# A change to a kernel

A Trainium2 kernel in raw Bass. Each change is traced through the code before it is run; then its result is given, and at the end why.

## The inputs

From the reference program:

~~~python
kernel_name = 'mk_xattn_ffn_d1_seqx_r4_b34ea5'
~~~

The reference program's inputs, by name, type and shape:

~~~text
x: float32 [8, 256, 256]
ctx_1024: float32 [8, 77, 256]
L0_xattn_ln_gamma: float32 [256]
L0_xattn_ln_beta: float32 [256]
L0_xattn_w_q: float32 [256, 1024]
L0_xattn_w_kv: float32 [256, 2048]
L0_xattn_w_out: float32 [1024, 256]
L0_xattn_b_out: float32 [256]
L0_xattn_gate: float32 [1]
L0_ffn_w_gate: int32 [768, 256]
L0_ffn_w_up: int32 [768, 256]
L0_ffn_w_down: int32 [256, 768]
~~~

## The kernel

This version passes the check below. Parts that the changes do not touch are left out, as marked.

~~~python
from contextlib import ExitStack
import concourse.bass as bass
from concourse import mybir
F32 = mybir.dt.float32
F32R = mybir.dt.float32r
I32 = mybir.dt.int32
ACT = mybir.ActivationFunctionType
ALU = mybir.AluOpType
AXIS_X = mybir.AxisListType.X
P = 128
BANK = 512
HEADS = 16
EPS = 1e-5
RSQRT_SEED = 0x5F3759DF
HOISTED = 2
MISC_BANKS = (6, 7, 3)
SCORE_BANKS = (0, 1, 2)
LAST_BANKS = (1, 2, 4, 5, 0, 7)
LAST_X1T_BANKS = (0, 6)
LAST_DOWN_BANKS = (3, 6)
PE_ORDER = "T0 S2 T1 X1T S3 V0 XT G0 G1 G2 T2 G3 S0 T3 G4 G5 V1 S1 O0 O1 D0 D1".split()
DVE_ORDER = "LN1 M2 LN Z2 X1 M3 O0 H0 Z3 H1 H2 M0 H3 H4 O1 Z0 H5 M1 R0 Z1 R1 AG Y0 Y1".split()
ACT_ORDER = "Ta C0 C1 E2 X1 O0 X WO t0 t1 E3 t2 h0 C2 Tb t3 h1 C3 h2 t4 E0 h3 O1 h4 t5 h5 E1".split()
POOL_ORDER = "P2 Ta X h0 P3 B WO h1 h2 h3 h4 Tb P0 h5 P1 XS2".split()
SP_ORDER = "RES V LN WD OUT".split()
PE_END = "O0.7 O1.7 xa D0.7 ga0 ga1 ga2 ga3 ga4 ga5 xb D1.7 gb0 gb1 gb2 gb3 gb4 gb5 da db".split()
ACT_END = "xa ta0 ta1 ha0 ta2 ha1 ta3 ha2 ta4 ha3 ta5 xb ha4 tb0 ha5 tb1 hb0 tb2 hb1 tb3 hb2 tb4 hb3 tb5 hb4 hb5".split()
DVE_END = ("R0.7 na0 na1 na2 na3 na4 na5 na6 na7 na8 na9 na10 na11 la R1.7 xa nb0 nb1 nb2 Y0.7 nb3 nb4 Ha0 nb5 nb6 Ha1 nb7 nb8 Ha2 "
           "nb9 nb10 nb11 lb Ha3 Ha4 xb Ha5 Hb0 Y1.7 Hb1 Hb2 Hb3 Hb4 Hb5 ya yb").split()
POOL_END = "ha0 ha1 ha2 ha3 ha4 ha5 hb0 hb1 hb2 hb3 hb4 hb5".split()
PE_START = "v0 XT v1 v2 v3 S0 v4 FL S1 v5 v6 v7 v8 v9".split()
ACT_START = "Ta X v0 v1 v2 v3 Tb v4 E0 v5 TG E1 v6 v7 v8 v9".split()
DVE_START = "LN B0 B1 B2 BC M0 BR s4 M1 Z0 Z1 s5 s6 s7 BI".split()
POOL_START = "XS F0 F1 F2 Ta X Tb P0 P1".split()
ACT_TS = "1 3 5 6 8 10 12 13 15".split()
STATS_AFTER = "k2 w0 w1 k3 k4 w2 t2 t3".split()
V_BANKS = (4, 5, None, 2, 3, 4, 5, 4, 3, None)
FIRST_X = 4
CTX_FIRST = 3
WARM_UP = (8, 2)
EXACT = 4096.0
QUANT = 1.0 / 127.0
def xattn_ffn_kernel(nc, x, ctx_in, ln_gamma, ln_beta, w_q, w_kv, w_out, b_out, gate,
                     w_gate, w_up, w_down, out):
    B, S, D = x.shape
    K = ctx_in.shape[1]
    INNER = w_q.shape[1]
    DH = INNER // HEADS
    HID = w_gate.shape[0]
    DC = D // P
    NT = S // P
    IC = INNER // P
    FC = HID // P
    HK = HEADS * K
    HG = HEADS // 2
    HB = HG // 2
    CR = B * K
    RC = (CR + P - 1) // P
    HALF = B // 2
    HC = HALF * K
    SCALE = DH ** -0.5
    NU = 2 * NT
    GK = HG * K
    BK = HB * K
    Q = NT * P
    WP = 4
    WK_AT = (0, 1, 2, 4, 6, IC)
    VS = 4
    LN_STEPS = 2 + 9
    X_STEPS = 4 + 12
# ... lines 71 to 74 left out
    v_scratch = nc.dram_tensor("v_scratch", (CR, INNER), F32, kind="Internal").ap()
    whole, weights_in, parts_in, before_loop = ExitStack(), ExitStack(), ExitStack(), ExitStack()
    with whole:
        def sem(name):
            return whole.enter_context(nc.semaphore(name))
        def sb(name, shape, dt=F32, where=whole):
            return where.enter_context(nc.sbuf_tensor(name, shape, dt))
# ... lines 82 to 109 left out
        wg = sb("wg", [P, DC, HID], F32R)
        wu = sb("wu", [P, DC, HID], F32R)
        wd = sb("wd", [P, FC, D], F32R)
# ... lines 113 to 147 left out
        h_hi = sb("h_hi", [P, FC, Q], F32R)
        h_lo = sb("h_lo", [P, FC, Q], F32R)
# ... lines 150 to 164 left out
        ps = whole.enter_context(nc.psum_tensor("ps", [P, 8, BANK], F32))
# ... lines 166 to 177 left out
        s_float = [sem(f"{n}_made_float") for n in ("wg", "wu", "wd")]
        s_large = [sem(f"largest_of_{n}") for n in ("wg", "wu", "wd")]
        s_row, s_rows = sem("largest_of_a_partition"), sem("largest_of_partitions_transposed")
        s_flag = sem("inexact_flag_step")
        s_wf = [sem(f"{n}_in_place") for n in ("wg", "wu", "wd")]
# ... lines 183 to 186 left out
        xt_done, x2t_done, gu_done = sem("xt_done"), sem("x2t_done"), sem("gu_done")
        down_done, proj_done = sem("down_done"), sem("proj_done")
        max_done, sub_done, sum_done, rec_done = sem("max_done"), sem("sub_done"), sem("sum_done"), sem("rec_done")
        olo_done, x2lo_done, gated, hid_done = sem("olo_done"), sem("x2lo_done"), sem("gated"), sem("hid_done")
        x1_done, stat_done, ln_step, x1hat_done = sem("x1_done"), sem("stat_done"), sem("ln_step"), sem("x1hat_done")
# ... lines 192 to 195 left out
        thi_done, tanh_done, hhi_done = sem("thi_done"), sem("tanh_done"), sem("hhi_done")
        x2hi_done, xn_done, xnhi_done = sem("x2hi_done"), sem("xn_done"), sem("xnhi_done")
        probs_done, tlo_done, hlo_done = sem("probs_done"), sem("tlo_done"), sem("hlo_done")
        xres_biased, xnlo_done = sem("xres_biased"), sem("xnlo_done")
        shared = [n for n in PE_ORDER if n in ("X1T", "XT", "G0", "G1", "G2", "G3", "G4", "G5", "D0", "D1", "O0", "O1")]
        bank = {n: MISC_BANKS[i % len(MISC_BANKS)] for i, n in enumerate(shared)}
# ... lines 202 to 220 left out
        def wait(eng, s, value):
            if isinstance(value, int) and value <= 0:
                return
            eng.wait_ge(s, value)
# ... lines 225 to 253 left out
        def job_of(token):
            if token[0] == "v":
                return first_v + int(token[1:])
# ... lines 257 to 264 left out
        holder, before = {}, []
# ... lines 266 to 268 left out
        def evacuated(eng, n):
            if n in by_act:
                eng.wait_ge(s_act, by_act[n])
            if n in by_dve:
                eng.wait_ge(s_dve, by_dve[n])
        def residual_of(b, ago=0):
            return stream[:, (b + ago) % 2]
        def x_room(b):
            return x_ln[:] if b == 0 else x_rooms[:, (b - 1) % 4 * NT:((b - 1) % 4 + 1) * NT, :]
        def score_bank(b, u, r):
            return SCORE_BANKS[(2 * NU * b + 2 * u + r) % len(SCORE_BANKS)]
        def last(b):
            return isinstance(b, int) and b == B
        def hid_of(b, f):
            return t_all[:, 0, f, 0:Q] if last(b) else hid[:, f % 2, :]
        def tanh_of(b, f):
            return t_all[:, 1, f, 0:Q] if last(b) else tanh_g[:, f % 2, :]
        def gate_up_psum(b, f):
            return ps[:, LAST_BANKS[f], :] if last(b) else ps[:, bank[f"G{f}"], :]
        def tile(t):
            return slice(t * P, (t + 1) * P)
        def count_in_tile(t, f):
            return FC * (B - 1) + FC * t + f + 1
        def down_psum(b, t):
            return ps[:, LAST_DOWN_BANKS[t] if last(b) else bank[f"D{t}"], 0:D]
        def x1t_psum(t):
            return ps[:, LAST_X1T_BANKS[t], 0:DC * P].rearrange("p (c q) -> p c q", c=DC)
        def rows(r):
            return min(P, CR - r * P)
        def psum_of(n):
            j, b = jobs[n], banks_of(n)[0]
            if j[0] == "ctx":
                return ps[:, b, 0:DC * P].rearrange("p (c r) -> p c r", c=DC)[:, :, 0:rows(j[1])]
            if j[0] == "v":
                return ps[0:rows(j[1]), b, :]
            if j[0] == "k":
                return ps[:, b:b + 2, 0:HC]
            if j[0] == "t":
                return ps[:, b:b + 2, 0:HC].rearrange("p e (b k) -> p e b k", k=K)
            return ps[:, b, :].rearrange("p (c r) -> p c r", c=2)
        def v_slot(r):
            return r if r < VS else VS - 2
        def target(n):
            j = jobs[n]
            if j[0] == "v":
                return v_out[0:rows(j[1]), v_slot(j[1]), j[2] * BANK:(j[2] + 1) * BANK]
            if j[0] == "wg":
                return wg_t[:, :, j[1] * 2 * P:(j[1] + 1) * 2 * P]
            if j[0] == "wu":
                return wu_t[:, :, j[1] * 2 * P:(j[1] + 1) * 2 * P]
            if j[0] == "wd":
                return wd_t[:, 2 * j[1]:2 * j[1] + 2, :]
            return t_all[:, j[3], j[2] * HALF:(j[2] + 1) * HALF,
                         2 * j[1] * K:2 * (j[1] + 1) * K].rearrange("p b (e k) -> p e b k", e=2)
        def parts(n):
            j = jobs[n]
            if j[0] == "ctx":
                cols = slice(j[1] * P, j[1] * P + rows(j[1]))
                return [(psum_of(n), ct_hi[:, :, cols], ct_lo[:, :, cols])]
            if j[0] == "k":
                return [(psum_of(n), kt_hi[:, j[1], :].rearrange("p (n c) -> p n c", n=2),
                         kt_lo[:, j[1], :].rearrange("p (n c) -> p n c", n=2))]
            pairs = slice(2 * j[1], 2 * j[1] + 2)
            return [(psum_of(n), wqt_hi[:, pairs, :], wqt_lo[:, pairs, :])]
        def rsqrt(step, r, v, half, tmp):
            tt = nc.gpsimd.tensor_tensor
            n = v.shape[1]
            step(tt(half, v, consts[:, 1, 0:n], ALU.mult))
            step(nc.gpsimd.tensor_scalar(r.bitcast(I32), v.bitcast(I32), -0.5, RSQRT_SEED, ALU.mult, ALU.add))
            for _ in range(3):
                step(tt(tmp, r, r, ALU.mult))
                step(tt(tmp, tmp, half, ALU.mult))
                step(tt(tmp, tmp, consts[:, 2, 0:n], ALU.add))
                step(tt(r, tmp, r, ALU.mult))
        def start(order, stages):
            for name in order:
                part, fn, *args = stages.get(name, (None, None))
                if part == "start":
                    fn(*args)
                elif part == "next":
                    fn(0, *args)
                else:
                    stages["job"](job_of(name))
        def finish(order, stages):
            for token in order:
                name, _, b = token.partition(".")
                part, fn, *args = stages[name]
                if b:
                    fn(int(b), *args)
                else:
                    fn(*args)
        def body(order, stages, b, now=True, ffn=True, nxt=True, later=()):
# ... lines 361 to 374 left out
        def first_round(order, stages):
            body(order, stages, 0, ffn=False)
        def other_rounds(order, stages, later=()):
            for b in range(1, B - 1):
                body(order, stages, b)
            body(order, stages, B - 1, nxt=False, later=later)
# ... lines 381 to 383 left out
            def weights_in_place(i):
                if i == 1:
                    sp.wait_ge(s_wol, 1)
                if i == 2:
                    sp.wait_ge(s_ln, 2 * X_STEPS)
                for f in range(FC // 2):
                    evacuated(sp, first_f + i * FC // 2 + f)
                sp.dma_start((wg, wu, wd)[i][:].bitcast(F32), (wg_t, wu_t, wd_t)[i][:]).then_inc(s_wf[i], 16)
            def load_res(b):
                if isinstance(b, int) and b == 0:
                    sp.wait_ge(s_job, last_v + 1)
                if isinstance(b, int) and b == 1:
                    sp.wait_ge(s_wf[0], 16)
                if not (isinstance(b, int) and b < 2):
                    sp.wait_ge(y_out, 16 * (b - 1))
                sp.dma_start(residual_of(b), x_dram[:, b]).then_inc(xres_in, 16)
            def load_ln(n):
                if n < B:
                    sp.wait_ge(xhat_done, NT * n)
                    sp.dma_start(x_ln[:], x_dram[:, n]).then_inc(xln_in, 16)
            def store(b):
                if last(b):
                    for t in range(NT):
                        sp.wait_ge(y_done, NT * (b - 1) + t + 1)
                        sp.dma_start(out_dram[:, b - 1, t], residual_of(b, 1)[:, t]).then_inc(y_out, 16)
                    return
                sp.wait_ge(y_done, NT * b)
                sp.dma_start(out_dram[:, b - 1], residual_of(b, 1)).then_inc(y_out, 16)
            def load_v(n):
                if isinstance(n, int) and n == 1:
                    weights_in_place(0)
                    weights_in_place(1)
                    for s in s_vrow:
                        sp.wait_ge(s, 16)
                wait(sp, pv_done, NU * n)
                sp.dma_start(v[:], v_scratch.rearrange("(b k) n -> b k n", k=K)[n]).then_inc(v_in, 16)
# ... lines 420 to 429 left out
            def load_room(b):
                sp.dma_start(x_room(b), x_dram[:, b]).then_inc(s_xs[(b - 1) % 4], 16)
# ... lines 432 to 465 left out
        def _(pe):
# ... lines 467 to 542 left out
            def warm_up(at, times):
                for _ in range(times):
                    mm(ps[:, at, 0:P], ident[:], ident[:], start=True, stop=True)
            def transpose_largest():
                pe.wait_ge(s_row, 1)
                pe.wait_ge(xn_done, DC)
                nc.tensor.transpose(ps[0:1, bank["XT"], 0:P], largest_row[:], ident[:]).then_inc(s_rows, 1)
# ... lines 550 to 555 left out
            def claim(b, name):
                if isinstance(b, int) and b < 0:
                    return
                user = last_user(b, name)
                if user:
                    pe.wait_ge(*user)
# ... lines 562 to 626 left out
            def transpose_x1(b):
                pe.wait_ge(x1hat_done, NT * b)
                for c in range(DC):
                    for t in range(NT):
                        ins = nc.tensor.transpose(ps[:, bank["X1T"], c * Q + t * P:c * Q + (t + 1) * P],
                                                  x1_hat[:, t, c * P:(c + 1) * P], ident[:])
                ins.then_inc(x2t_done, 1)
            def transpose_x1_tile(t):
                pe.wait_ge(x1hat_done, NT * (B - 1) + t + 1)
                if t == 1:
                    pe.wait_ge(x1_done, NT * B)
                for c in range(DC):
                    ins = nc.tensor.transpose(x1t_psum(t)[:, c, :], x1_hat[:, t, c * P:(c + 1) * P], ident[:])
                ins.then_inc(x2t_done, 1)
            def whole(ap, general):
                return ap.bitcast(F32) if general else ap
            def gate_up(b, f, general):
                if f == 0:
                    pe.wait_ge(s_wf[0], 16)
                    pe.wait_ge(s_wf[1], 16)
                    pe.wait_ge(x2hi_done, b)
                claim(b, f"G{f}")
                fs = slice(f * P, (f + 1) * P)
                o = gate_up_psum(b, f)
                for w, at in ((wg, 0), (wu, Q)):
                    for x2 in (x2_hi, x2_lo):
                        if f == 0 and at == 0 and x2 is x2_lo:
                            pe.wait_ge(x2lo_done, b)
                        for c in range(DC):
                            ins = mm(o[:, at:at + Q], whole(w[:, c, fs], general), whole(x2[:, c, :], general),
                                     start=x2 is x2_hi and c == 0, stop=x2 is x2_lo and c == DC - 1)
                ins.then_inc(gu_done, 1)
            def gate_up_tile(t, f, general):
                if f == 0:
                    pe.wait_ge(x2hi_done, B + t)
                if t == 1:
                    pe.wait_ge(hid_done, count_in_tile(0, f))
                elif LAST_BANKS[f] == bank["D0"]:
                    pe.wait_ge(y_done, NT * (B - 2) + 1)
                fs = slice(f * P, (f + 1) * P)
                o = gate_up_psum(B, f)
                for w, at in ((wg, t * P), (wu, Q + t * P)):
                    for x2 in (x2_hi, x2_lo):
                        if f == 0 and w is wg and x2 is x2_lo:
                            pe.wait_ge(x2lo_done, B + t)
                        for c in range(DC):
                            ins = mm(o[:, at:at + P], whole(w[:, c, fs], general), whole(x2[:, c, tile(t)], general),
                                     start=x2 is x2_hi and c == 0, stop=x2 is x2_lo and c == DC - 1)
                ins.then_inc(gu_done, 1)
            def down_tile(t, general):
                if t == 0:
                    pe.wait_ge(y_done, NT * (B - 1))
                o = ps[:, LAST_DOWN_BANKS[t], 0:D]
                for f in range(FC):
                    pe.wait_ge(hhi_done, count_in_tile(t, f))
                    mm(o, whole(h_hi[:, f, tile(t)], general), whole(wd[:, f, :], general), start=f == 0, stop=False)
                    pe.wait_ge(hlo_done, count_in_tile(t, f))
                    ins = mm(o, whole(h_lo[:, f, tile(t)], general), whole(wd[:, f, :], general), start=False, stop=f == FC - 1)
                ins.then_inc(down_done, 1)
            def down(b, t, general):
                if t == 0:
                    pe.wait_ge(s_wf[2], 16)
                claim(b, f"D{t}")
                o = ps[:, bank[f"D{t}"], 0:D]
                ts = slice(t * P, (t + 1) * P)
                for f in range(FC):
                    if t == 0:
                        pe.wait_ge(hhi_done, FC * (b - 1) + f + 1)
                    mm(o, whole(h_hi[:, f, ts], general), whole(wd[:, f, :], general), start=f == 0, stop=False)
                    if t == 0:
                        pe.wait_ge(hlo_done, FC * (b - 1) + f + 1)
                    ins = mm(o, whole(h_lo[:, f, ts], general), whole(wd[:, f, :], general), start=False, stop=f == FC - 1)
                ins.then_inc(down_done, 1)
            def project(b, t):
                if isinstance(b, int) and b == 0 and t == 0:
# ... lines 702 to 714 left out
            def stages_of(general):
                stages = {"X1T": ("ffn", transpose_x1), "XT": ("next", transpose_x)}
                for u in range(NU):
                    stages[f"S{u}"] = ("next" if u < HOISTED else "now", scores, u)
                    stages[f"T{u}"] = ("now", transpose_probs, u // NT, u % NT)
                for t in range(NT):
                    stages[f"V{t}"] = ("now", values, t)
                    stages[f"D{t}"] = ("ffn", down, t, general)
                    stages[f"O{t}"] = ("now", project, t)
                for f in range(FC):
                    stages[f"G{f}"] = ("ffn", gate_up, f, general)
                stages["job"], stages["fill"] = job, lambda name: job(stand_in[name])
                for t in range(NT):
                    stages["x" + "ab"[t]] = ("start", transpose_x1_tile, t)
                    stages["d" + "ab"[t]] = ("start", down_tile, t, general)
                    for f in range(FC):
                        stages["g" + "ab"[t] + str(f)] = ("start", gate_up_tile, t, f, general)
                stages["FL"] = ("start", transpose_largest)
                return stages
            start(PE_START, stages_of(False))
            pe.wait_ge(s_flag, 2)
            inexact_here = pe.value_load(inexact[0:1, 0:1])
            with pe.If(inexact_here > 0):
                first_round(PE_ORDER, stages_of(True))
                other_rounds(PE_ORDER, stages_of(True), PE_END)
                finish(PE_END, stages_of(True))
            with pe.Else():
                first_round(PE_ORDER, stages_of(False))
                other_rounds(PE_ORDER, stages_of(False), PE_END)
                finish(PE_END, stages_of(False))
        @block.scalar
        def _(act):
            def copy(n):
                act.wait_ge(s_job, n + 1)
                if n < first_t:
                    for part in parts(n):
                        ins = nc.scalar.copy(part[1], part[0])
                    ins.then_inc(s_act, 1)
                else:
                    if jobs[n][0] == "v" and jobs[n][1] == VS:
                        act.wait_ge(s_vrow[v_slot(VS)], 16)
                    nc.scalar.copy(target(n), psum_of(n)).then_inc(s_act, 1)
            def wk_part(i):
                cols = slice(WK_AT[i] * P, WK_AT[i + 1] * P)
                act.wait_ge(s_wk[WK_AT[i] * WP // IC], 16)
                nc.scalar.copy(wk_hi[:, :, cols], wk_raw[:, :, cols]).then_inc(s_wkh, 1)
            def wout_hi():
                act.wait_ge(s_in["wo"], 16)
                act.wait_ge(s_job, last_v + 1)
                nc.scalar.copy(wo_hi[:], wo_raw[:]).then_inc(s_woh, 1)
# ... lines 765 to 773 left out
            def tanh_of_gate():
                act.wait_ge(s_in["small"], 64)
                nc.scalar.activation(tgate[:], tgate[:], ACT.Tanh).then_inc(s_tgate, 1)
            def exponentials(b, u):
                act.wait_ge(sub_done, 2 * (NU * b + u + 1))
                nc.scalar.activation(probs[:, u, :], probs[:, u, :], ACT.Exp, scale=SCALE).then_inc(exp_done, 1)
# ... lines 780 to 803 left out
            def split_t(n, g):
                if isinstance(n, int) and n == 0:
                    act.wait_ge(s_job, last_t + 1)
                    act.wait_ge(s_dve, max(by_dve[m] for m in by_dve if m <= last_t))
                    act.wait_ge(s_act, max(by_act[m] for m in by_act if m <= last_t))
                if not (isinstance(n, int) and n == 0):
                    act.wait_ge(scores_done, 2 * (NU * (n - 1) + NT * (g + 1)))
                    act.wait_ge(tlo_done, 2 * (n - 1) + g + 1)
                nc.scalar.copy(t_hi[:, :, g * GK:(g + 1) * GK],
                               t_all[:, :, n, g * GK:(g + 1) * GK]).then_inc(thi_done, 1)
            def affine_x(n):
# ... lines 815 to 820 left out
                for c in range(DC):
                    nc.scalar.activation(xn[:, c, :], ps[:, bank["XT"], c * Q:(c + 1) * Q], ACT.Identity,
                                         scale=gamma[:, c:c + 1], bias=beta[:, c:c + 1]).then_inc(xn_done, 1)
                act.wait_ge(xn_done, DC * (n + 1))
                if not (isinstance(n, int) and n == 0):
                    act.wait_ge(scores_done, 2 * NU * n)
                nc.scalar.copy(xn_hi[:], xn[:]).then_inc(xnhi_done, 1)
            def split_x2(b):
                act.wait_ge(x2t_done, b)
                nc.scalar.copy(x2_hi[:], ps[:, bank["X1T"], :].rearrange("p (c q) -> p c q", c=DC)).then_inc(x2hi_done, 1)
            def split_x2_tile(t):
                act.wait_ge(x2t_done, B + t)
                nc.scalar.copy(x2_hi[:, :, tile(t)], x1t_psum(t)).then_inc(x2hi_done, 1)
            def tanh_tile(t, f):
                act.wait_ge(gu_done, count_in_tile(t, f))
                nc.scalar.activation(tanh_of(B, f)[:, tile(t)], gate_up_psum(B, f)[:, tile(t)], ACT.Tanh,
                                     scale=QUANT / 2).then_inc(tanh_done, 1)
            def split_h_tile(t, f):
                act.wait_ge(hid_done, count_in_tile(t, f))
                nc.scalar.copy(h_hi[:, f, tile(t)], hid_of(B, f)[:, tile(t)]).then_inc(hhi_done, 1)
            def tanh(b, f):
                act.wait_ge(gu_done, FC * (b - 1) + f + 1)
                if f >= 2:
                    act.wait_ge(gated, FC * (b - 1) + f - 1)
                nc.scalar.activation(tanh_of(b, f), gate_up_psum(b, f)[:, 0:Q], ACT.Tanh,
                                     scale=QUANT / 2).then_inc(tanh_done, 1)
            def split_h(b, f):
                if b == 1 and f == 0:
                    act.wait_ge(s_wf[2], 16)
                act.wait_ge(hid_done, FC * (b - 1) + f + 1)
                nc.scalar.copy(h_hi[:, f, :], hid_of(b, f)).then_inc(hhi_done, 1)
            stages = {"X1": ("ffn", split_x2), "X": ("next", affine_x),
                      "Ta": ("next", split_t, 0), "Tb": ("next", split_t, 1)}
# ... lines 854 to 857 left out
                stages[f"O{g}"] = ("now", copy_o, g)
            for f in range(FC):
                stages[f"t{f}"] = ("ffn", tanh, f)
                stages[f"h{f}"] = ("ffn", split_h, f)
            for t in range(NT):
                stages["x" + "ab"[t]] = ("start", split_x2_tile, t)
                for f in range(FC):
                    stages["t" + "ab"[t] + str(f)] = ("start", tanh_tile, t, f)
                    stages["h" + "ab"[t] + str(f)] = ("start", split_h_tile, t, f)
            stages["job"], stages["WO"], stages["TG"] = copy, ("first", wout_hi), ("start", tanh_of_gate)
            start(ACT_START, stages)
            first_round(ACT_ORDER, stages)
            other_rounds(ACT_ORDER, stages, ACT_END)
            finish(ACT_END, stages)
        @block.gpsimd
        def _(pool):
            nc.gpsimd.memset(ident[:], 0.0).then_inc(s_ident0, 1)
            pool.wait_ge(s_ident0, 1)
            nc.gpsimd.affine_select(out=ident[:], in_=ident[:], compare_op=ALU.not_equal, fill=1.0,
                                    base=0, pattern=[[-1, P]], channel_multiplier=1).then_inc(s_ident, 1)
            for i, value in enumerate((EPS, -0.5, 1.5)):
                nc.gpsimd.memset(consts[:, i, :], value).then_inc(consts_set, 1)
            for i in range(len(WK_AT) - 1):
                cols = slice(WK_AT[i] * P, WK_AT[i + 1] * P)
                pool.wait_ge(s_wkh, i + 1)
                nc.gpsimd.tensor_tensor(wk_lo[:, :, cols], wk_raw[:, :, cols], wk_hi[:, :, cols].bitcast(F32),
                                        ALU.subtract).then_inc(s_wkl, 1)
            pool.wait_ge(s_in["wv"], 16)
            nc.gpsimd.tensor_copy(wv_hi, wv_raw[:]).then_inc(s_wvh, 1)
            pool.wait_ge(s_wvh, 1)
            nc.gpsimd.tensor_tensor(wv_lo, wv_raw[:], wv_hi.bitcast(F32), ALU.subtract).then_inc(s_wvl, 1)
            steps = [0]
            def step(ins):
                steps[0] += 1
                ins.then_inc(s_ln, 1)
                if steps[0] % X_STEPS > 0:
                    pool.wait_ge(s_ln, steps[0])
            def x_scales(first, end):
                pool.wait_ge(consts_set, 3)
                pool.wait_ge(s_aggr, NT * end)
                at = slice(NT * first, NT * end)
                step(nc.gpsimd.tensor_copy(mean1[:, at], mv1[:, at, 0]))
                step(nc.gpsimd.tensor_scalar(var1[:, at], mv1[:, at, 1], 1.0 + EPS, EPS * EPS, ALU.mult, ALU.add))
                rsqrt(step, rstd1[:, at], var1[:, at], half1[:, at], tmp1[:, at])
                assert steps[0] % X_STEPS == 0
            def to_float(i):
                name, raw = (("wg", wg_raw), ("wu", wu_raw), ("wd", wd_raw))[i]
                pool.wait_ge(s_in[name], 16)
                nc.gpsimd.tensor_copy(raw[:], raw[:].bitcast(I32)).then_inc(s_float[i], 1)
            def wout_lo():
                pool.wait_ge(s_woh, 1)
                nc.gpsimd.tensor_tensor(wo_lo[:], wo_raw[:], wo_hi[:].bitcast(F32), ALU.subtract).then_inc(s_wol, 1)
            def normalise(b, u):
                pool.wait_ge(rec_done, NU * b + u + 1)
                p = probs[:, u, :].rearrange("p (h k) -> p h k", k=K)
                nc.gpsimd.tensor_tensor(p, p, total[:, u, :].unsqueeze(2).to_broadcast([P, HG, K]),
                                        ALU.mult).then_inc(probs_done, 1)
            def split_t(n, g):
                pool.wait_ge(thi_done, 2 * n + g + 1)
                cols = slice(g * GK, (g + 1) * GK)
                nc.gpsimd.tensor_tensor(t_lo[:, :, cols], t_all[:, :, n, cols], t_hi[:, :, cols].bitcast(F32),
                                        ALU.subtract).then_inc(tlo_done, 1)
            def split_xn(n):
                pool.wait_ge(xnhi_done, n + 1)
                nc.gpsimd.tensor_tensor(xn_lo[:], xn[:], xn_hi[:].bitcast(F32), ALU.subtract).then_inc(xnlo_done, 1)
            def split_h(b, f):
                if b == 1 and f == 0:
                    pool.wait_ge(s_wf[2], 16)
                pool.wait_ge(hhi_done, FC * (b - 1) + f + 1)
                nc.gpsimd.tensor_tensor(h_lo[:, f, :], hid_of(b, f), h_hi[:, f, :].bitcast(F32),
                                        ALU.subtract).then_inc(hlo_done, 1)
            def split_h_tile(t, f):
                pool.wait_ge(hhi_done, count_in_tile(t, f))
                nc.gpsimd.tensor_tensor(h_lo[:, f, tile(t)], hid_of(B, f)[:, tile(t)], h_hi[:, f, tile(t)].bitcast(F32),
                                        ALU.subtract).then_inc(hlo_done, 1)
            def bias_x(b):
                if isinstance(b, int) and b == 0:
                    pool.wait_ge(s_bias, 1)
                pool.wait_ge(xres_in, 16 * (b + 1))
                nc.gpsimd.tensor_tensor(residual_of(b), residual_of(b), bias[:].unsqueeze(1).to_broadcast([P, NT, D]),
                                        ALU.add).then_inc(xres_biased, 1)
            stages = {"Ta": ("next", split_t, 0), "Tb": ("next", split_t, 1), "B": ("now", bias_x),
                      "X": ("next", split_xn)}
            for u in range(NU):
                stages[f"P{u}"] = ("next" if u < HOISTED else "now", normalise, u)
            for f in range(FC):
                stages[f"h{f}"] = ("ffn", split_h, f)
                for t in range(NT):
                    stages["h" + "ab"[t] + str(f)] = ("start", split_h_tile, t, f)
            stages["XS"], stages["XS2"] = ("start", x_scales, 0, FIRST_X), ("first", x_scales, FIRST_X, B)
            stages["WO"] = ("first", wout_lo)
            for i in range(3):
                stages[f"F{i}"] = ("start", to_float, i)
            start(POOL_START, stages)
            first_round(POOL_ORDER, stages)
# ... lines 953 to 955 left out
        def _(dve):
            def copy(n):
                dve.wait_ge(s_job, n + 1)
                if n < first_t:
                    dve.wait_ge(s_act, by_act[n])
                    for psum, hi, lo in parts(n):
                        ins = nc.vector.tensor_tensor(lo, psum, hi.bitcast(F32), ALU.subtract)
                    ins.then_inc(s_dve, 1)
                else:
                    nc.vector.tensor_copy(target(n), psum_of(n)).then_inc(s_dve, 1)
            def stat(i):
                b, t = i // NT, i % NT
                if b == 0:
                    dve.wait_ge(xln_in, 16)
                else:
                    dve.wait_ge(s_xs[(b - 1) % 4], 16 * ((b - 1) // 4 + 1))
                if i >= 2:
                    dve.wait_ge(s_aggr, i - 1)
                nc.vector.bn_stats(stats1[:, i % 2, :], x_room(b)[:, t, :]).then_inc(s_stat, 1)
                dve.wait_ge(s_stat, i + 1)
                nc.vector.bn_aggr(mv1[:, i, :], stats1[:, i % 2, :]).then_inc(s_aggr, 1)
            def stats_of(b):
                for t in range(NT):
                    stat(NT * b + t)
            def gated_bias():
                dve.wait_ge(s_tgate, 1)
                nc.vector.tensor_scalar(bias[:], bias[:], tgate[:, 0:1], None, ALU.mult).then_inc(s_bias, 1)
            def largest_weight(i):
                dve.wait_ge(s_float[i], 1)
                raw = (wg_raw, wu_raw, wd_raw)[i]
                nc.vector.tensor_reduce(largest[:, i:i + 1], raw[:].rearrange("p a b -> p (a b)"), AXIS_X, ALU.max,
                                        apply_absolute_value=True).then_inc(s_large[i], 1)
            def largest_of_partition():
                for s in s_large:
                    dve.wait_ge(s, 1)
                nc.vector.reduce_max(largest_row[:], largest[:], AXIS_X).then_inc(s_row, 1)
            def exactness():
                dve.wait_ge(s_rows, 1)
                nc.vector.reduce_max(largest_of_all[:], ps[0:1, bank["XT"], 0:P], AXIS_X).then_inc(s_flag, 1)
                dve.wait_ge(s_flag, 1)
                nc.vector.tensor_scalar(inexact[:], largest_of_all[:], EXACT, None, ALU.is_gt).then_inc(s_flag, 1)
# ... lines 997 to 1019 left out
            def sums(b, u):
                dve.wait_ge(exp_done, NU * b + u + 1)
                if not (isinstance(b, int) and b == 0):
                    dve.wait_ge(probs_done, NU * (b - 1) + u + 1)
                nc.vector.reduce_sum(total[:, u, :], probs[:, u, :].rearrange("p (h k) -> p h k", k=K),
                                     AXIS_X).then_inc(sum_done, 1)
                dve.wait_ge(sum_done, NU * b + u + 1)
                nc.vector.reciprocal(total[:, u, :], total[:, u, :]).then_inc(rec_done, 1)
            def split_o(b, g):
                for i in range(2):
                    n = 2 * g + i
                    dve.wait_ge(ohi_done, NU * b + n + 1)
                    if n == 0:
                        wait(dve, proj_done, NT * b)
                    nc.vector.tensor_tensor(o_lo[:, 2 * n:2 * n + 2, :],
                                            ps_p[:, i, :].rearrange("p (i q) -> p i q", i=2),
                                            o_hi[:, 2 * n:2 * n + 2, :].bitcast(F32), ALU.subtract).then_inc(olo_done, 1)
            def split_x2(b):
                dve.wait_ge(x2hi_done, b)
                nc.vector.tensor_tensor(x2_lo[:], ps[:, bank["X1T"], :].rearrange("p (c q) -> p c q", c=DC),
                                        x2_hi[:].bitcast(F32), ALU.subtract).then_inc(x2lo_done, 1)
            def hidden(b, f):
                n = FC * (b - 1) + f
                dve.wait_ge(tanh_done, n + 1)
                if f >= 2:
                    dve.wait_ge(hlo_done, n - 1)
                nc.vector.scalar_tensor_tensor(hid_of(b, f), tanh_of(b, f), 1.0,
                                               gate_up_psum(b, f)[:, 0:Q], ALU.add, ALU.mult).then_inc(gated, 1)
                dve.wait_ge(gated, n + 1)
                nc.vector.tensor_tensor(hid_of(b, f), hid_of(b, f), gate_up_psum(b, f)[:, Q:2 * Q],
                                        ALU.mult).then_inc(hid_done, 1)
            def normalise_x(n):
                if n in (0, FIRST_X):
                    dve.wait_ge(s_ln, X_STEPS if n == 0 else 2 * X_STEPS)
                dve.wait_ge(xln_in, 16 * (n + 1))
                if not (isinstance(n, int) and n == 0):
                    dve.wait_ge(xt_done, n)
                for t in range(NT):
                    col = NT * n + t
                    at = slice(col, col + 1) if isinstance(n, int) else bass.ds(col, 1)
                    nc.vector.tensor_scalar(x_hat[:, t, :], x_ln[:, t, :], mean1[:, at], rstd1[:, at],
                                            ALU.subtract, ALU.mult).then_inc(xhat_done, 1)
            def result(b, t):
                dve.wait_ge(down_done, NT * (b - 1) + t + 1)
                x1 = residual_of(b, 1)[:, t, :]
                nc.vector.scalar_tensor_tensor(x1, down_psum(b, t), 0.5 * QUANT ** 3, x1, ALU.mult, ALU.add).then_inc(y_done, 1)
            def residual(b, t):
                dve.wait_ge(proj_done, NT * b + t + 1)
                if t == 0:
                    dve.wait_ge(xres_biased, b + 1)
                x1 = residual_of(b)[:, t, :]
                nc.vector.scalar_tensor_tensor(x1, ps[:, bank[f"O{t}"], 0:D], tgate[:, 0:1], x1,
                                               ALU.mult, ALU.add).then_inc(x1_done, 1)
                dve.wait_ge(x1_done, NT * b + t + 1)
                nc.vector.bn_stats(stats[:, t, :], x1).then_inc(stat_done, 1)
            def aggregate(b):
                if b == B - 1:
                    return
                dve.wait_ge(stat_done, NT * (b + 1))
                nc.vector.memset(spare[:], 0.0).then_inc(spare_cleared, 1)
                for t in range(NT):
                    nc.vector.bn_aggr(mv[:, t, :], stats[:, t, :]).then_inc(aggr_done, 1)
                norm_scale(b)
# ... lines 1083 to 1085 left out
                def step(ins):
                    done[0] += 1
                    ins.then_inc(ln_step, 1)
                    if done[0] < LN_STEPS * (b + 1):
                        dve.wait_ge(ln_step, done[0])
# ... lines 1091 to 1098 left out
            def normalise_x1(b):
                dve.wait_ge(ln_step, LN_STEPS * (b + 1))
                for t in range(NT):
                    nc.vector.tensor_scalar(x1_hat[:, t, :], residual_of(b)[:, t, :], mv[:, t, 0:1], rstd[:, t:t + 1],
                                            ALU.subtract, ALU.mult).then_inc(x1hat_done, 1)
            def scale_step_tile(t, i):
# ... lines 1105 to 1115 left out
                if i == 2:
                    nc.vector.tensor_scalar(rstd[:, col].bitcast(I32), var_eps[:, col].bitcast(I32), -0.5, RSQRT_SEED,
                                            ALU.mult, ALU.add).then_inc(ln_step, 1)
                elif i % 3 == 0:
                    nc.vector.tensor_tensor(tmp[:, col], rstd[:, col], rstd[:, col], ALU.mult).then_inc(ln_step, 1)
                elif i % 3 == 1:
                    nc.vector.scalar_tensor_tensor(tmp[:, col], tmp[:, col], -0.5, var_eps[:, col], ALU.mult,
                                                   ALU.mult).then_inc(ln_step, 1)
                else:
                    nc.vector.scalar_tensor_tensor(rstd[:, col], tmp[:, col], 1.5, rstd[:, col], ALU.add,
                                                   ALU.mult).then_inc(ln_step, 1)
            def normalise_x1_tile(t):
                dve.wait_ge(ln_step, LN_STEPS * (B + t))
                nc.vector.tensor_scalar(x1_hat[:, t, :], residual_of(B, 1)[:, t, :], mv[:, t, 0:1], rstd[:, t:t + 1],
                                        ALU.subtract, ALU.mult).then_inc(x1hat_done, 1)
            def split_x2_tile(t):
                dve.wait_ge(x2hi_done, B + t)
                nc.vector.tensor_tensor(x2_lo[:, :, tile(t)], x1t_psum(t), x2_hi[:, :, tile(t)].bitcast(F32),
                                        ALU.subtract).then_inc(x2lo_done, 1)
            def hidden_tile(t, f):
                n = count_in_tile(t, f)
                h, psum = hid_of(B, f)[:, tile(t)], gate_up_psum(B, f)
                dve.wait_ge(tanh_done, n)
                nc.vector.scalar_tensor_tensor(h, tanh_of(B, f)[:, tile(t)], 1.0, psum[:, tile(t)], ALU.add,
                                               ALU.mult).then_inc(gated, 1)
                dve.wait_ge(gated, n)
                nc.vector.tensor_tensor(h, h, psum[:, Q + t * P:Q + (t + 1) * P], ALU.mult).then_inc(hid_done, 1)
            stages = {"X1": ("ffn", split_x2), "LN": ("next", normalise_x), "AG": ("now", aggregate),
                      "LN1": ("ffn", lambda b: normalise_x1(b - 1))}
            for u in range(NU):
                stages[f"M{u}"] = ("next" if u < HOISTED else "now", maxima, u)
                stages[f"Z{u}"] = ("next" if u < HOISTED else "now", sums, u)
            for t in range(NT):
# ... lines 1149 to 1151 left out
            for f in range(FC):
                stages[f"H{f}"] = ("ffn", hidden, f)
            for t in range(NT):
                name = "ab"[t]
                stages["l" + name] = ("start", normalise_x1_tile, t)
                stages["x" + name] = ("start", split_x2_tile, t)
                stages["y" + name] = ("start", result, B, t)
                for i in range(LN_STEPS + 1):
                    stages[f"n{name}{i}"] = ("start", scale_step_tile, t, i)
                for f in range(FC):
                    stages[f"H{name}{f}"] = ("start", hidden_tile, t, f)
            for b in range(FIRST_X, B):
                stages[f"s{b}"] = ("start", stats_of, b)
            stages["BI"] = ("start", gated_bias)
            stages["job"] = copy
            for i in range(3):
                stages[f"B{i}"] = ("start", largest_weight, i)
# ... lines 1169 to 1174 left out
_INS = ["x", "ctx_1024", "L0_xattn_ln_gamma", "L0_xattn_ln_beta", "L0_xattn_w_q", "L0_xattn_w_kv",
        "L0_xattn_w_out", "L0_xattn_b_out", "L0_xattn_gate", "L0_ffn_w_gate", "L0_ffn_w_up", "L0_ffn_w_down"]
def kernel(**inputs):
# ... lines 1178 to 1182 left out
    for name in _INS:
        a = np.ascontiguousarray(inputs[name])
        arrays[f"in_{name}"] = a
        args.append(nc.dram_tensor(f"in_{name}", a.shape, mybir.dt.from_np(a.dtype), kind="ExternalInput").ap())
    shape = arrays["in_x"].shape
    args.append(nc.dram_tensor("out", shape, F32, kind="ExternalOutput").ap())
# ... lines 1189 to 1192 left out
~~~

## The check

Each version is built for the chip and then run in the instruction-level simulator with its race detector on. The run must end, and the outputs must be finite and agree with the reference within bounds. A version can fail by a data race, a semaphore race, a deadlock, NaN or inf, wrong values, a read of memory that it has not written, or a refusal by the build. The simulator fills memory that was never written with NaN and refuses most reads of bytes that still belong to an earlier tile. The race detector takes semaphore waits and drains, with what follows from them, as order. Queue order serves between TensorE's matmuls and transposes, except in the row-tile case below; on another engine it does not order a compute instruction's write after an earlier compute instruction's read, whatever the distance. It also counts as data races, when nothing orders them, two engines on one PSUM bank and 32-partition quadrant, reads included; two matmuls from different row tiles of one tiling mode into one bank and quadrant; and two Pool instructions in which different Q7 cores both read or both write the same 16 partitions, the cores being counted from each operand's start partition. A wait on an engine's compute instruction covers its earlier compute instructions. Most reads of SBUF or PSUM bytes last written under another tensor's name are refused, padding included.

## Change 1, to the kernel above

~~~diff
--- before.py
+++ after.py
@@ -15,19 +15,21 @@
 HOISTED = 2
 MISC_BANKS = (6, 7, 3)
 SCORE_BANKS = (0, 1, 2)
-LAST_BANKS = (1, 2, 4, 5, 0, 7)
-LAST_X1T_BANKS = (0, 6)
-LAST_DOWN_BANKS = (3, 6)
+LAST_BANKS = (4, 5, 7, 6, 0, 1)
+LAST_X1T_BANKS = (0, 2)
+LAST_DOWN_BANKS = (2, 3)
+FORMER_DOWN_BANK = 1
 PE_ORDER = "T0 S2 T1 X1T S3 V0 XT G0 G1 G2 T2 G3 S0 T3 G4 G5 V1 S1 O0 O1 D0 D1".split()
 DVE_ORDER = "LN1 M2 LN Z2 X1 M3 O0 H0 Z3 H1 H2 M0 H3 H4 O1 Z0 H5 M1 R0 Z1 R1 AG Y0 Y1".split()
 ACT_ORDER = "Ta C0 C1 E2 X1 O0 X WO t0 t1 E3 t2 h0 C2 Tb t3 h1 C3 h2 t4 E0 h3 O1 h4 t5 h5 E1".split()
 POOL_ORDER = "P2 Ta X h0 P3 B WO h1 h2 h3 h4 Tb P0 h5 P1 XS2".split()
 SP_ORDER = "RES V LN WD OUT".split()
-PE_END = "O0.7 O1.7 xa D0.7 ga0 ga1 ga2 ga3 ga4 ga5 xb D1.7 gb0 gb1 gb2 gb3 gb4 gb5 da db".split()
-ACT_END = "xa ta0 ta1 ha0 ta2 ha1 ta3 ha2 ta4 ha3 ta5 xb ha4 tb0 ha5 tb1 hb0 tb2 hb1 tb3 hb2 tb4 hb3 tb5 hb4 hb5".split()
-DVE_END = ("R0.7 na0 na1 na2 na3 na4 na5 na6 na7 na8 na9 na10 na11 la R1.7 xa nb0 nb1 nb2 Y0.7 nb3 nb4 Ha0 nb5 nb6 Ha1 nb7 nb8 Ha2 "
-           "nb9 nb10 nb11 lb Ha3 Ha4 xb Ha5 Hb0 Y1.7 Hb1 Hb2 Hb3 Hb4 Hb5 ya yb").split()
-POOL_END = "ha0 ha1 ha2 ha3 ha4 ha5 hb0 hb1 hb2 hb3 hb4 hb5".split()
+PE_END = "O0.7 O1.7 G5.7 p0 p1 xa xb g0 q0 q1 g1 g2 g3 g4 g5 d0 d1 e0 e1".split()
+ACT_END = ("E3.7 t0.7 t1.7 t2.7 h0.7 C2.7 t3.7 h1.7 C3.7 h2.7 t4.7 h3.7 O1.7 h4.7 xa t5.7 xb h5.7 "
+           "t0.8 t1.8 h0.8 t2.8 h1.8 t3.8 h2.8 t4.8 h3.8 t5.8 h4.8 h5.8").split()
+DVE_END = ("Z3.7 H0.7 H1.7 H2.7 H3.7 H4.7 O1.7 R0.7 na0 na1 na2 na3 na4 na5 na6 na7 na8 na9 na10 na11 R1.7 nb0 nb1 la nb2 nb3 "
+           "nb4 nb5 nb6 nb7 nb8 nb9 nb10 nb11 lb xa H5.7 xb H0.8 Y0.7 H1.8 Y1.7 H2.8 H3.8 H4.8 H5.8 Y0.8 Y1.8").split()
+POOL_END = "P3.7 h0.7 h1.7 B.7 h2.7 h3.7 h4.7 h5.7 h0.8 h1.8 h2.8 h3.8 h4.8 h5.8".split()
 PE_START = "v0 XT v1 v2 v3 S0 v4 FL S1 v5 v6 v7 v8 v9".split()
 ACT_START = "Ta X v0 v1 v2 v3 Tb v4 E0 v5 TG E1 v6 v7 v8 v9".split()
 DVE_START = "LN B0 B1 B2 BC M0 BR s4 M1 Z0 Z1 s5 s6 s7 BI".split()
@@ -287,10 +289,10 @@
             return ps[:, LAST_BANKS[f], :] if last(b) else ps[:, bank[f"G{f}"], :]
         def tile(t):
             return slice(t * P, (t + 1) * P)
-        def count_in_tile(t, f):
-            return FC * (B - 1) + FC * t + f + 1
         def down_psum(b, t):
-            return ps[:, LAST_DOWN_BANKS[t] if last(b) else bank[f"D{t}"], 0:D]
+            if last(b):
+                return ps[:, LAST_DOWN_BANKS[t], 0:D]
+            return ps[:, FORMER_DOWN_BANK if b == B - 1 and t == 0 else bank[f"D{t}"], 0:D]
         def x1t_psum(t):
             return ps[:, LAST_X1T_BANKS[t], 0:DC * P].rearrange("p (c q) -> p c q", c=DC)
         def rows(r):
@@ -656,33 +658,41 @@
                             ins = mm(o[:, at:at + Q], whole(w[:, c, fs], general), whole(x2[:, c, :], general),
                                      start=x2 is x2_hi and c == 0, stop=x2 is x2_lo and c == DC - 1)
                 ins.then_inc(gu_done, 1)
-            def gate_up_tile(t, f, general):
+            def gate_up_last(f, general):
                 if f == 0:
-                    pe.wait_ge(x2hi_done, B + t)
-                if t == 1:
-                    pe.wait_ge(hid_done, count_in_tile(0, f))
-                elif LAST_BANKS[f] == bank["D0"]:
+                    pe.wait_ge(x2hi_done, B + 1)
+                if LAST_BANKS[f] == bank["G5"]:
+                    pe.wait_ge(hid_done, FC * (B - 1))
+                if LAST_BANKS[f] == bank["O1"]:
+                    pe.wait_ge(x1_done, NT * B)
+                if LAST_BANKS[f] == FORMER_DOWN_BANK:
                     pe.wait_ge(y_done, NT * (B - 2) + 1)
                 fs = slice(f * P, (f + 1) * P)
                 o = gate_up_psum(B, f)
-                for w, at in ((wg, t * P), (wu, Q + t * P)):
+                for w, at in ((wg, 0), (wu, Q)):
                     for x2 in (x2_hi, x2_lo):
                         if f == 0 and w is wg and x2 is x2_lo:
-                            pe.wait_ge(x2lo_done, B + t)
+                            pe.wait_ge(x2lo_done, B + 1)
                         for c in range(DC):
-                            ins = mm(o[:, at:at + P], whole(w[:, c, fs], general), whole(x2[:, c, tile(t)], general),
+                            ins = mm(o[:, at:at + Q], whole(w[:, c, fs], general), whole(x2[:, c, :], general),
                                      start=x2 is x2_hi and c == 0, stop=x2 is x2_lo and c == DC - 1)
                 ins.then_inc(gu_done, 1)
-            def down_tile(t, general):
-                if t == 0:
+            def down_piece(b, t, first, end, general):
+                if b == B and t == 1 and first == 0:
                     pe.wait_ge(y_done, NT * (B - 1))
-                o = ps[:, LAST_DOWN_BANKS[t], 0:D]
-                for f in range(FC):
-                    pe.wait_ge(hhi_done, count_in_tile(t, f))
-                    mm(o, whole(h_hi[:, f, tile(t)], general), whole(wd[:, f, :], general), start=f == 0, stop=False)
-                    pe.wait_ge(hlo_done, count_in_tile(t, f))
-                    ins = mm(o, whole(h_lo[:, f, tile(t)], general), whole(wd[:, f, :], general), start=False, stop=f == FC - 1)
-                ins.then_inc(down_done, 1)
+                if b == B - 1 and t == 1 and first == 0:
+                    pe.wait_ge(x1_done, NT * (B - 1) + 1)
+                o = down_psum(b, t)
+                ts = slice(t * P, (t + 1) * P)
+                for f in range(first, end):
+                    if t == 0:
+                        pe.wait_ge(hhi_done, FC * (b - 1) + f + 1)
+                    mm(o, whole(h_hi[:, f, ts], general), whole(wd[:, f, :], general), start=f == 0, stop=False)
+                    if t == 0:
+                        pe.wait_ge(hlo_done, FC * (b - 1) + f + 1)
+                    ins = mm(o, whole(h_lo[:, f, ts], general), whole(wd[:, f, :], general), start=False, stop=f == FC - 1)
+                if end == FC:
+                    ins.then_inc(down_done, 1)
             def down(b, t, general):
                 if t == 0:
                     pe.wait_ge(s_wf[2], 16)
@@ -726,9 +736,12 @@
                 stages["job"], stages["fill"] = job, lambda name: job(stand_in[name])
                 for t in range(NT):
                     stages["x" + "ab"[t]] = ("start", transpose_x1_tile, t)
-                    stages["d" + "ab"[t]] = ("start", down_tile, t, general)
-                    for f in range(FC):
-                        stages["g" + "ab"[t] + str(f)] = ("start", gate_up_tile, t, f, general)
+                    stages[f"p{t}"] = ("start", down_piece, B - 1, t, 0, FC - 1, general)
+                    stages[f"q{t}"] = ("start", down_piece, B - 1, t, FC - 1, FC, general)
+                    stages[f"d{t}"] = ("start", down_piece, B, t, 0, FC - 1, general)
+                    stages[f"e{t}"] = ("start", down_piece, B, t, FC - 1, FC, general)
+                for f in range(FC):
+                    stages[f"g{f}"] = ("start", gate_up_last, f, general)
                 stages["FL"] = ("start", transpose_largest)
                 return stages
             start(PE_START, stages_of(False))
@@ -831,16 +844,9 @@
             def split_x2_tile(t):
                 act.wait_ge(x2t_done, B + t)
                 nc.scalar.copy(x2_hi[:, :, tile(t)], x1t_psum(t)).then_inc(x2hi_done, 1)
-            def tanh_tile(t, f):
-                act.wait_ge(gu_done, count_in_tile(t, f))
-                nc.scalar.activation(tanh_of(B, f)[:, tile(t)], gate_up_psum(B, f)[:, tile(t)], ACT.Tanh,
-                                     scale=QUANT / 2).then_inc(tanh_done, 1)
-            def split_h_tile(t, f):
-                act.wait_ge(hid_done, count_in_tile(t, f))
-                nc.scalar.copy(h_hi[:, f, tile(t)], hid_of(B, f)[:, tile(t)]).then_inc(hhi_done, 1)
             def tanh(b, f):
                 act.wait_ge(gu_done, FC * (b - 1) + f + 1)
-                if f >= 2:
+                if f >= 2 and not last(b):
                     act.wait_ge(gated, FC * (b - 1) + f - 1)
                 nc.scalar.activation(tanh_of(b, f), gate_up_psum(b, f)[:, 0:Q], ACT.Tanh,
                                      scale=QUANT / 2).then_inc(tanh_done, 1)
@@ -861,9 +867,6 @@
                 stages[f"h{f}"] = ("ffn", split_h, f)
             for t in range(NT):
                 stages["x" + "ab"[t]] = ("start", split_x2_tile, t)
-                for f in range(FC):
-                    stages["t" + "ab"[t] + str(f)] = ("start", tanh_tile, t, f)
-                    stages["h" + "ab"[t] + str(f)] = ("start", split_h_tile, t, f)
             stages["job"], stages["WO"], stages["TG"] = copy, ("first", wout_hi), ("start", tanh_of_gate)
             start(ACT_START, stages)
             first_round(ACT_ORDER, stages)
@@ -926,10 +929,6 @@
                 pool.wait_ge(hhi_done, FC * (b - 1) + f + 1)
                 nc.gpsimd.tensor_tensor(h_lo[:, f, :], hid_of(b, f), h_hi[:, f, :].bitcast(F32),
                                         ALU.subtract).then_inc(hlo_done, 1)
-            def split_h_tile(t, f):
-                pool.wait_ge(hhi_done, count_in_tile(t, f))
-                nc.gpsimd.tensor_tensor(h_lo[:, f, tile(t)], hid_of(B, f)[:, tile(t)], h_hi[:, f, tile(t)].bitcast(F32),
-                                        ALU.subtract).then_inc(hlo_done, 1)
             def bias_x(b):
                 if isinstance(b, int) and b == 0:
                     pool.wait_ge(s_bias, 1)
@@ -942,8 +941,6 @@
                 stages[f"P{u}"] = ("next" if u < HOISTED else "now", normalise, u)
             for f in range(FC):
                 stages[f"h{f}"] = ("ffn", split_h, f)
-                for t in range(NT):
-                    stages["h" + "ab"[t] + str(f)] = ("start", split_h_tile, t, f)
             stages["XS"], stages["XS2"] = ("start", x_scales, 0, FIRST_X), ("first", x_scales, FIRST_X, B)
             stages["WO"] = ("first", wout_lo)
             for i in range(3):
@@ -1041,7 +1038,7 @@
             def hidden(b, f):
                 n = FC * (b - 1) + f
                 dve.wait_ge(tanh_done, n + 1)
-                if f >= 2:
+                if f >= 2 and not last(b):
                     dve.wait_ge(hlo_done, n - 1)
                 nc.vector.scalar_tensor_tensor(hid_of(b, f), tanh_of(b, f), 1.0,
                                                gate_up_psum(b, f)[:, 0:Q], ALU.add, ALU.mult).then_inc(gated, 1)
@@ -1132,14 +1129,6 @@
                 dve.wait_ge(x2hi_done, B + t)
                 nc.vector.tensor_tensor(x2_lo[:, :, tile(t)], x1t_psum(t), x2_hi[:, :, tile(t)].bitcast(F32),
                                         ALU.subtract).then_inc(x2lo_done, 1)
-            def hidden_tile(t, f):
-                n = count_in_tile(t, f)
-                h, psum = hid_of(B, f)[:, tile(t)], gate_up_psum(B, f)
-                dve.wait_ge(tanh_done, n)
-                nc.vector.scalar_tensor_tensor(h, tanh_of(B, f)[:, tile(t)], 1.0, psum[:, tile(t)], ALU.add,
-                                               ALU.mult).then_inc(gated, 1)
-                dve.wait_ge(gated, n)
-                nc.vector.tensor_tensor(h, h, psum[:, Q + t * P:Q + (t + 1) * P], ALU.mult).then_inc(hid_done, 1)
             stages = {"X1": ("ffn", split_x2), "LN": ("next", normalise_x), "AG": ("now", aggregate),
                       "LN1": ("ffn", lambda b: normalise_x1(b - 1))}
             for u in range(NU):
@@ -1155,11 +1144,8 @@
                 name = "ab"[t]
                 stages["l" + name] = ("start", normalise_x1_tile, t)
                 stages["x" + name] = ("start", split_x2_tile, t)
-                stages["y" + name] = ("start", result, B, t)
                 for i in range(LN_STEPS + 1):
                     stages[f"n{name}{i}"] = ("start", scale_step_tile, t, i)
-                for f in range(FC):
-                    stages[f"H{name}{f}"] = ("start", hidden_tile, t, f)
             for b in range(FIRST_X, B):
                 stages[f"s{b}"] = ("start", stats_of, b)
             stages["BI"] = ("start", gated_bias)
~~~

### Trace

1. The diff, in order.
 - Constants: `LAST_BANKS` (4,5,7,6,0,1), `LAST_X1T_BANKS` (0,2), `LAST_DOWN_BANKS` (2,3), new `FORMER_DOWN_BANK` 1; four END lists rewritten.
 - `count_in_tile` goes; `down_psum` gives bank 1 for b = B-1, t = 0.
 - PE: `gate_up_tile` becomes `gate_up_last` (both tiles); `down_tile` becomes `down_piece` (an f range); stages p, q, d, e, g.
 - ACT: `tanh_tile` and `split_h_tile` go; `tanh` skips its `gated` wait for the last batch.
 - Pool: `split_h_tile` goes.
 - DVE: `hidden_tile`, ya and yb go; `hidden` skips its `hlo_done` wait for the last batch.

2. Numbers. The suffix .7 is B-1, so B = 8; NT = 2, FC = 6, DC = 2, Q = 256. `shared` in PE_ORDER is X1T, XT, G0..G5, O0, O1, D0, D1, dealt over (6,7,3): X1T 6, XT 7, G0 3, G1 6, G2 7, G3 3, G4 6, G5 7, O0 3, O1 6, D0 7, D1 3.

3. Does each engine still run every round-7 stage once? ACT moves E3, t0 to t5, C2, C3, O1 and h0 to h5 to its END list; DVE moves Z3, H0 to H5, O1, R0, R1, Y0, Y1; Pool moves P3, B and the h's. On PE, D0.7 and D1.7 leave the list, and p/q do that work. How `body` treats `D0` and `D1` in round 7 with `later` lies in its omitted lines. Should those still issue `down(7,0)` before the END list, it would wait `hhi_done` 42, which needs G5.7 behind it. The omitted lines decide; no finding is rested on them.

4. Is there a cycle among the END queues? E3.7 needs only the subtractions after M3, then Z3, P3 and PE's T3 follow. H0 to H4 need G0 to G4; T3 stands before G4, and P3 is now first on Pool. H2 to H4 wait `hlo_done` for f-2, met by Pool h0 to h2. ACT O1 needs V1, behind C3. DVE O1 follows H4, then PE projects O0, O1 and runs G5.7. p0 waits `hhi_done` and `hlo_done` 37 to 41, available from h0 to h4. Moving on, la and lb precede PE's xa and xb; ACT xa stands ahead of t5, and DVE lb ahead of H5. Nothing here waits backwards.

5. The reciprocal step counter: la now follows nb1. `normalise_x1_tile` waits `LN_STEPS*(B+t)` = 88 for t = 0. Could a tile-b increment satisfy it early? All these increments are on DVE, whose queue the Trainium skill's PSUM page calls strict FIFO, and na11 precedes nb0. The inner waits of `scale_step_tile` are omitted.

6. Bank 1, p0. Old contents are scores, read by `maxima` on DVE; M3 precedes H0.7 in DVE_ORDER. `pe.wait_ge(hhi_done, ...)` reaches 37 after ACT's h0.7, which waited `hid_done` 37, which is H0.7's. The score reads are covered before p0's first matmul.

7. Bank 3, p1: `pe.wait_ge(x1_done, NT * (B - 1) + 1)` = 15, incremented by R0.7, the reader of O0 in bank 3. Closed.

8. Transposes. xa writes bank 0 after `x1hat_done` 15, an increment by DVE behind M3. xb writes bank 2 after 16 and `x1_done` 16. ACT xa waits `x2t_done` 8 (seven full rounds plus one), DVE `x2hi_done` 8. Can ACT overwrite `x2_hi` while G5.7 reads it? G5.7 precedes xa on PE, where matmuls finish in order, so 8 covers it. The same chain protects `x2_lo`.

9. `gate_up_last`. g0 waits `x2hi_done` 9, and `x2lo_done` 9 before its low half. Banks 4 and 5 held attention values; DVE's O1.7 read precedes R1.7, and xb's `x1_done` 16 wait covers it, while ACT's O1.7 precedes its xb copy, covered by `x2hi_done` 9. g2, bank 7: `hid_done` 42 covers H5.7, itself after t5.7. g3, bank 6: `x1_done` 16 covers R1's O1 read. g4, bank 0: both xa readers lie under the 9s. g5, bank 1: `y_done` 2*6+1 = 13 is Y0.7, which reads `down_psum(7,0)`, also bank 1. The order is reachable: Y0.7 sits after H0.8, which needs only g0, and q0 precedes g5.

10. Split accumulation. p0 opens bank 1 with `start=f == 0` over f 0..4; q0 adds f = 5. Between them PE writes banks 3, 0, 2 and 4. By the Trainium skill's PSUM page, first_mm clears only its own bank, so bank 1's sum survives; p1 to q1 in bank 3 likewise sees no other start. d0/d1 and e0/e1 use banks 2 and 3 with none between in those banks. `down_done` increments only at `end == FC`: 13, 14, 15, 16, matching `result`.

11. d0, bank 2: xb's readers were covered by the 9s. d1, bank 3: `y_done` 14 covers Y1.7. Both pieces' second tiles skip the h waits, but the first tile's earlier waits in the same queue cover them: p0 covers p1, q0 covers q1.

12. Can h0.8 overwrite `h_hi[:,0]` while round 7's products need it? h0.8 waits `hid_done` 43, behind t0.8 and `gu_done` 43, incremented by g0. p0 and p1, readers of f 0..4, precede g0. For f = 5, g5 follows q0 and q1, so `gu_done` 48 covers them. Pool's `h_lo` write follows `hhi_done` in each case.

13. Dropped waits. `tanh_of(8,f)` and `hid_of(8,f)` are `t_all[:, 1, f, 0:Q]` and `t_all[:, 0, f, 0:Q]`, one slot per f, so no slot is reused and the `gated` and `hlo_done` waits guarded nothing there. H f.8 still waits `tanh_done` 43+f, and its second instruction waits `gated`. The old `t_all` readers, the `split_t` stages, finished before round 7's scores through `tlo_done`.

14. Stores wait `y_done` 15 and 16, now Y0.8 and Y1.8. `result(8,t)` reads banks 2 and 3, as d/e write. R1 and Y touch different `stream` halves in round 7. The counts agree.

15. Weighing. Every printed dependency closes: banks, counters, accumulation groups and buffer reuse. The riskiest new access is g5 into bank 1, still holding the former down product; `pe.wait_ge(y_done, NT * (B - 2) + 1)` closes it. The open point is `body`'s handling of D0 and D1 in round 7, which would be a deadlock if they were issued there. On the printed lines a pass is forecast.

Verdict before the run: it passes the check (chance of passing: 64 in 100).

### Result

The version deadlocked.

~~~text
DeadlockException: Deadlock detected!
simulate(): machine quiescent with 13 timeline(s) still parked — deadlock:
  Core 0: PE waits for DVE, DVE waits for PE.
  The program has branches, so an instruction said to be still to come may never run.
  Core 0: PE is stuck at I-5241 (EventSemaphore, just before kernel.py:705): hid_done (Sem169) is 41 and must be >= 42. DVE I-7902 (TensorTensor, kernel.py:1046) would add 1, but comes 34 instructions after I-7836, where DVE is stuck; 6 more instructions would add to it.
  Core 0: DVE is stuck at I-7836 (EventSemaphore, just before kernel.py:1068): proj_done (Sem161) is 14 and must be >= 15. PE I-5310 (Matmult, kernel.py:723) would add 1, but comes 49 instructions after I-524
~~~

## Trying a fix

Step 3 found it: PE's parked wait, at line 705 inside `down`, wants `hid_done` 42 (likely from `claim`), one above 41, before G5.7. DVE's `proj_done`, 14 of 15, awaits O0.7 behind it. The message is cut. `down` must emit nothing for `B - 1`, whatever `body` does.

~~~diff
--- before.py
+++ after.py
@@ -695,4 +695,6 @@
                     ins.then_inc(down_done, 1)
             def down(b, t, general):
+                if b == B - 1:
+                    return
                 if t == 0:
                     pe.wait_ge(s_wf[2], 16)
~~~

With `down` empty in round 7, PE reaches O0.7, O1.7 and G5.7, and p and q alone make that round's products, so `down_done` still ends at 16. The wait on `s_wf[2]` is already met in earlier rounds. The END lists close when walked through. The remaining risk is a race or count in left-out lines, such as those of `scale_step_tile`, which the deadlock kept from running. Chance of passing: 77 in 100.

The patched version passed the check.

The run confirms that keeping `down` out of round 7 ends the deadlock and that the rest of the change passes, in the simulator and not on a chip. The early return cures the fault: p and q make both products, with no wait added and no part of the change given up. The tokens `D0` and `D1` stay in `PE_ORDER`, as empty calls in round 7; the skip list `later` is the other place to mend.

## Why change 1 failed

A token in an END list also tells `other_rounds` which stage of round B-1 to leave to `finish`. `PE_END` is passed as `later`, and before the change it held `D0.7` and `D1.7`. Giving that work to p and q took both tokens out, and nothing else kept `down` from running. The lines of `body` that use `later` are left out; that `down` ran in round 7 is shown by the message and by the patch that passed. A chip would be harmed likewise (not run): the Trainium skill on debugging hangs names an unsatisfiable set of semaphore waits as a cause.

The trace in hindsight. Step 3 reached the place and let it go: it rested nothing on the omitted lines, and step 15 forecast a pass with the point open. The printed lines gave strong evidence. PE and ACT pass their END lists as `later`, and the old `PE_END` held `O0.7`, `O1.7`, `D0.7` and `D1.7`, all stages of `PE_ORDER`. Had the body run them too, the products and their counts would have been made twice in a passing kernel. So a stage's membership of `later` had to be what removes it, and the change ended it for D0 and D1.

The wait that step 3 named was also late: PE stops ahead of the first product, not on `hhi_done` 42 at f = 5. Step 4's "Nothing here waits backwards" holds for the END lists, which the patched version keeps as they are, but not for the whole queues. Its "then PE projects O0, O1 and runs G5.7" left out D0 and D1, which stand ahead of them at the end of round 7's `PE_ORDER`. Step 15's "Every printed dependency closes" is false for the same reason. Step 3 also counts R0, R1, Y0 and Y1 as moved, though the old `DVE_END` already held them; nothing turns on that.

To carry over. When a change replaces tokens in a list that also tells an earlier loop what to skip, check for each removed token whether that loop now issues it, which may repeat work given to other tokens, and whether it then waits for work deferred behind it on the same engine.
